# A change to a kernel

A Trainium2 kernel in raw Bass. Each change is traced through the code before it is run; then its result is given, and at the end why.

## The inputs

From the reference program:

~~~python
kernel_name = 'mk_adj_preln_d1_adj_r2_bb32ed'
_drawn_inputs = setup_inputs
def setup_inputs(seed: int=0):
    np.random.seed(seed)
    _w = jnp.asarray
    def _rec_inputs():
        import jax
        import jax.numpy as jnp
        _gk = jax.random.key(seed)
        x = -8.776e-05 + 1 * jax.random.normal(jax.random.fold_in(_gk, 1), (10000, 128), jnp.float32)
        _a = jax.random.bernoulli(jax.random.fold_in(_gk, 2), 0.0016, (10000, 10000))
        _a = jnp.logical_or(_a, jnp.eye(10000, dtype=bool))
        _af = _a.astype(jnp.float32)
        _af = _af * jax.random.uniform(jax.random.fold_in(_gk, 3), (10000, 10000), jnp.float32, 0.05, 1)
        adj = _af
        return (x, adj)
    x, adj = _rec_inputs()
    def _L0_gnn_setup():
        import jax, jax.numpy as jnp
        import numpy as np
        N_USER = 10000
        N_ITEM = 10000
        HID = 128
        key = jax.random.key(seed)
        k1, k2, k3, k4, k5, k6, k7 = jax.random.split(key, 7)
        scale = 1.0 / np.sqrt(HID)
        return {'user_feat': jax.random.normal(k1, (N_USER, HID), dtype=jnp.float32), 'item_feat': jax.random.normal(k2, (N_ITEM, HID), dtype=jnp.float32), 'adj': jax.random.uniform(k3, (N_USER, N_ITEM), dtype=jnp.float32), 'W_item': jax.random.uniform(k4, (HID, HID), dtype=jnp.float32, minval=-scale, maxval=scale), 'b_item': jax.random.uniform(k5, (HID,), dtype=jnp.float32, minval=-scale, maxval=scale), 'W_user': jax.random.uniform(k6, (HID, HID), dtype=jnp.float32, minval=-scale, maxval=scale), 'b_user': jax.random.uniform(k7, (HID,), dtype=jnp.float32, minval=-scale, maxval=scale)}
    _L0_gnn_all = _L0_gnn_setup()
    _L0_gnn_in = {k: v for k, v in _L0_gnn_all.items() if k in ('item_feat', 'W_item', 'b_item', 'W_user', 'b_user')}
    del _L0_gnn_all
    return {'x': x, 'adj': adj, 'L0_gnn_item_feat': _L0_gnn_in['item_feat'], 'L0_gnn_W_item': _L0_gnn_in['W_item'], 'L0_gnn_b_item': _L0_gnn_in['b_item'], 'L0_gnn_W_user': _L0_gnn_in['W_user'], 'L0_gnn_b_user': _L0_gnn_in['b_user']}
def setup_inputs(seed=0):
    import zlib
    import numpy as np
    out = dict(_drawn_inputs(seed))
    spreads = {}
    factors = {}
    for name, (base, spread) in spreads.items():
        noise = np.random.default_rng([zlib.crc32(name.encode()), seed]).standard_normal(out[name].shape)
        drawn = base * np.exp(spread * noise) if base else spread * noise
        out[name] = jnp.asarray(drawn.astype(out[name].dtype))
    for name, factor in factors.items():
        out[name] = (out[name] * factor).astype(out[name].dtype)
    return out
~~~

## The kernel

This version passes the check below.

~~~python
from contextlib import ExitStack
import concourse.bass as bass
from concourse import mybir
P = 128
N_USER = 10000
N_ITEM = 10000
HID = 128
EPS = 1e-5
ACC_BANKS = 4
BANK_PITCH = 512
SLOT_W = ACC_BANKS * BANK_PITCH
BANK_W = 512
GROUP_W = ACC_BANKS * BANK_W
GROUPS = -(-N_USER // GROUP_W)
LAST_BANK_W = N_USER - (GROUPS * ACC_BANKS - 1) * BANK_W
BLOCK = 32
SLICES = HID // BLOCK
UNIT_BLOCKS = BANK_W // BLOCK
GROUP_BLOCKS = GROUP_W // BLOCK
WARM_BLOCKS = P // BLOCK
RING_GAP = 96
CHUNKS = N_ITEM // P
REM = N_ITEM - CHUNKS * P
A_SLOTS = 6
S_SLOTS = 3
LOADS = CHUNKS // A_SLOTS
SPLITS = CHUNKS // S_SLOTS
ROWS_BLOCK = 32
REM_AFTER = 2
TRIO = 3
TRIOS = CHUNKS // TRIO
TRIO_W = TRIO * P
H_BANKS = 2
LEAD = 2
ITEM_SLOTS = 2
PIECE_TRIOS = A_SLOTS // TRIO
PIECES = TRIOS // PIECE_TRIOS
PIECE_W = PIECE_TRIOS * TRIO_W
UNITS = ACC_BANKS
BODY = 12
H_REM_AT = 3 * BODY
REM_AT = H_REM_AT + 4
FREE = 1
SPLIT_TILES = 9
ROWS_AT = 5
PARTS = ACC_BANKS - 1
WARM_FIRST = 5
WARM_THEN = 8
assert 0 < LAST_BANK_W <= BANK_W <= BANK_PITCH and BANK_W % BLOCK == 0 and SLICES * BLOCK == P
assert CHUNKS % S_SLOTS == 0 and CHUNKS % A_SLOTS == 0 and CHUNKS % TRIO == 0 and A_SLOTS % TRIO == 0
assert PIECES * PIECE_TRIOS == TRIOS and PIECES == LOADS
assert REM < ROWS_BLOCK and ACC_BANKS * ROWS_BLOCK <= P
F32 = mybir.dt.float32
F32R = mybir.dt.float32r
ALU = mybir.AluOpType
ACT = mybir.ActivationFunctionType
AX_X = mybir.AxisListType.X
SUM_AT = 14
SUM_EVERY = 2
MEAN_AT = 23
CENTRE_AT = 26
SQUARE_AT = 29
SUM_SQUARES_AT = 30
EVERY = 5
VAR_AT = 48
EPS_AT = 51
SQRT_AT = 54
ROOT_AT = 55
NORM_AT = 57
USER_AT = 59
X_AT = 14
AHEAD = 2
def unit_at(c, at, every):
    k, rest = divmod(c - at, every)
    return k if rest == 0 and 0 <= k < UNITS else None
def bank_w(g, k):
    return LAST_BANK_W if g == GROUPS - 1 and k == ACC_BANKS - 1 else BANK_W
def blocks(g, k):
    return slice(k * UNIT_BLOCKS, k * UNIT_BLOCKS + -(-bank_w(g, k) // BLOCK))
def group_w(g):
    return sum(bank_w(g, k) for k in range(ACC_BANKS))
def graph_layer(nc, adj_tiles, adj_rem, ones_row, item_t, x_slices, x_t, mean_of, w_item_t, b_item_rows, w_user_t, b_user, out_t):
    with ExitStack() as ctx:
        def sb(name, shape, dt=F32):
            return ctx.enter_context(nc.sbuf_tensor(name, shape, dt))
        def sem(name):
            return ctx.enter_context(nc.semaphore(name))
        wi = sb("wi", [P, HID])
        wu = sb("wu", [P, HID])
        bi = sb("bi", [P, HID])
        sb("gap", [P, RING_GAP])
        hi_ring = sb("hi_ring", [P, S_SLOTS, SLOT_W], F32R)
        lo_ring = sb("lo_ring", [P, S_SLOTS, SLOT_W], F32R)
        h_hi = sb("h_hi", [P, CHUNKS, HID], F32R)
        h_lo = sb("h_lo", [P, CHUNKS, HID], F32R)
        a_ring = sb("a_ring", [P, A_SLOTS, SLOT_W])
        a_rem = sb("a_rem", [P, BANK_W])
        h_rem = sb("h_rem", [P, HID])
        items = sb("items", [P, ITEM_SLOTS, PIECE_W])
        items_rem = sb("items_rem", [P, REM])
        h_full = sb("h_full", [P, H_BANKS, TRIO, HID])
        h_full_rem = sb("h_full_rem", [REM, HID])
        spread = sb("spread", [P, P])
        y = sb("y", [P, ACC_BANKS, BANK_W])
        rows = sb("rows", [P, GROUP_BLOCKS, BLOCK])
        normed_t = sb("normed_t", [P, UNIT_BLOCKS, BLOCK])
        squares = normed_t
        stat = sb("stat", [P, 5, GROUP_BLOCKS])
        sums, var, std, inv, root = (stat[:, i, :] for i in range(5))
        banks = [[ctx.enter_context(nc.psum_tensor(f"acc{half}{k}", [P, 512], F32)) for k in range(ACC_BANKS)] for half in range(2)]
        h_banks, h_rem_bank, warm_bank = banks[1][2:4], banks[1][1], banks[1][0]
        def acc_of(g):
            return banks[g % 2]
        def means_of(g):
            return banks[(g + 1) % 2][0][:, 0:GROUP_BLOCKS]
        def variances_of(g):
            return banks[(g + 1) % 2][0][:, GROUP_BLOCKS:2 * GROUP_BLOCKS]
        bias_loaded = sem("bias_loaded")
        w_item_loaded = sem("w_item_loaded")
        user_loaded = sem("user_loaded")
        item_loaded = [sem(f"item_loaded{i}") for i in range(ITEM_SLOTS)]
        item_first_loaded = sem("item_first_loaded")
        item_rem_loaded = sem("item_rem_loaded")
        a_loaded = [sem(f"a_loaded{s}") for s in range(A_SLOTS)]
        part_hi = sem("part_hi")
        part_lo = sem("part_lo")
        rem_loaded = sem("rem_loaded")
        ones_loaded = sem("ones_loaded")
        rows_loaded = [sem(f"rows_loaded{k}") for k in range(UNITS)]
        warm_set = sem("warm_set")
        spread_loaded = sem("spread_loaded")
        h_done = sem("h_done")
        h_summed = sem("h_summed")
        h_hi_set = sem("h_hi_set")
        h_lo_set = sem("h_lo_set")
        h_rem_done = sem("h_rem_done")
        h_rem_summed = sem("h_rem_summed")
        rem_set = sem("rem_set")
        hi_written = sem("hi_written")
        lo_written = [sem(f"lo_written{s}") for s in range(A_SLOTS)]
        chunk_used = [sem(f"chunk_used{s}") for s in range(S_SLOTS)]
        acc_done = sem("acc_done")
        y_ready = [sem(f"y_ready{k}") for k in range(ACC_BANKS)]
        stored = sem("stored")
        last_stored = sem("last_stored")
        rem_used = sem("rem_used")
        chain = sem("chain")
        summed = sem("summed")
        mean_ready = sem("mean_ready")
        centred_ready = sem("centred_ready")
        squares_ready = sem("squares_ready")
        squares_summed = sem("squares_summed")
        variance_done = sem("variance_done")
        var_ready = sem("var_ready")
        std_ready = sem("std_ready")
        root_ready = sem("root_ready")
        normed_ready = sem("normed_ready")
        normed_t_ready = sem("normed_t_ready")
        user_done = sem("user_done")
        x_loaded = sem("x_loaded")
        block = ctx.enter_context(nc.Block())
        @block.sync
        def _(sp):
            def load_piece(piece):
                slot = piece % ITEM_SLOTS
                if piece >= ITEM_SLOTS:
                    sp.wait_ge(h_done, PIECE_TRIOS * (piece - ITEM_SLOTS + 1))
                sp.dma_start(items[:, slot, :], item_t[:, piece * PIECE_W:(piece + 1) * PIECE_W]).then_inc(item_loaded[slot], 16)
            def load_tile(g, c):
                s, turn = c % A_SLOTS, g * LOADS + c // A_SLOTS
                if turn > 0:
                    sp.wait_ge(lo_written[s], turn)
                sp.dma_start(a_ring[:, s, 0:group_w(g)], adj_tiles[g * CHUNKS + c, :, 0:group_w(g)]).then_inc(a_loaded[s], 16)
            def load_rem(g):
                if g > 0:
                    sp.wait_ge(rem_used, g)
                for k in range(ACC_BANKS):
                    row = k * ROWS_BLOCK
                    sp.dma_start(a_rem[row:row + REM, 0:bank_w(g, k)], adj_rem[g * ACC_BANKS + k, :, 0:bank_w(g, k)]).then_inc(rem_loaded, 16)
            def store(k):
                sp.wait_ge(y_ready[k], GROUPS)
                sp.dma_start(out_t[GROUPS - 1, :, k, 0:bank_w(GROUPS - 1, k)], y[:, k, 0:bank_w(GROUPS - 1, k)]).then_inc(last_stored, 16)
            sp.dma_start(items[:, 0, 0:TRIO_W], item_t[:, 0:TRIO_W]).then_inc(item_first_loaded, 16)
            load_tile(0, 0)
            sp.dma_start(items[:, 0, TRIO_W:PIECE_W], item_t[:, TRIO_W:PIECE_W]).then_inc(item_loaded[0], 16)
            load_tile(0, 1)
            load_tile(0, 2)
            load_piece(1)
            for c in range(3, A_SLOTS):
                load_tile(0, c)
            sp.dma_start(items_rem[:, :], item_t[:, CHUNKS * P:N_ITEM]).then_inc(item_rem_loaded, 16)
            sp.dma_start(wu[:, :], w_user_t).then_inc(user_loaded, 16)
            sp.dma_start(spread[:, :], mean_of).then_inc(spread_loaded, 16)
            for k in range(ACC_BANKS):
                row = k * ROWS_BLOCK + REM
                sp.dma_start(h_rem[row:row + 1, :], b_user).then_inc(user_loaded, 16)
                sp.dma_start(a_rem[row:row + 1, :], ones_row).then_inc(ones_loaded, 16)
            for g in range(GROUPS):
                for turn in range(LOADS):
                    if turn == REM_AFTER:
                        load_rem(g)
                    if g == 0 and 1 <= turn < PIECES - 1:
                        load_piece(turn + 1)
                    for s in range(A_SLOTS):
                        if g > 0 or turn > 0:
                            load_tile(g, turn * A_SLOTS + s)
            for k in range(ACC_BANKS):
                store(k)
            sp.wait_ge(last_stored, 16 * ACC_BANKS)
        @block.gpsimd
        def _(pool):
            nc.gpsimd.memset(normed_t[:, 0:WARM_BLOCKS, :], 1.0).then_inc(warm_set, 1)
            def load_rows(g, k):
                pool.dma_start(rows[:, blocks(g, k), :], x_slices[g, :, blocks(g, k), :]).then_inc(rows_loaded[k], 16)
            def load_x(g, k):
                pool.dma_start(y[:, k, 0:bank_w(g, k)], x_t[g, :, k, 0:bank_w(g, k)]).then_inc(x_loaded, 16)
            for g in range(GROUPS):
                if g > 0:
                    for k in range(ACC_BANKS):
                        pool.wait_ge(y_ready[k], g)
                        pool.dma_start(out_t[g - 1, :, k, :], y[:, k, :]).then_inc(stored, 16)
                    pool.wait_ge(stored, g * (16 * ACC_BANKS))
                if g == 0:
                    for k in range(UNITS):
                        pool.wait_ge(hi_written, ROWS_AT + EVERY * k)
                        load_rows(0, k)
                for k in range(UNITS):
                    pool.wait_ge(hi_written, g * CHUNKS + X_AT + k * BODY)
                    load_x(g, k)
                if g + 1 < GROUPS:
                    for k in range(UNITS):
                        pool.wait_ge(normed_t_ready, g * UNITS + k + 1)
                        load_rows(g + 1, k)
        @block.scalar
        def _(act):
            act.dma_start(wi[:, :], w_item_t).then_inc(w_item_loaded, 16)
            act.dma_start(bi[:, :], b_item_rows).then_inc(bias_loaded, 16)
            def tile_there(g, c):
                act.wait_ge(a_loaded[c % A_SLOTS], (g * LOADS + c // A_SLOTS + 1) * 16)
            def slot_free(g, c):
                uses = g * SPLITS + c // S_SLOTS
                if uses > 0:
                    act.wait_ge(chunk_used[c % S_SLOTS], uses)
            def round_hi(g, c):
                s, r = c % A_SLOTS, c % S_SLOTS
                tile_there(g, c)
                slot_free(g, c)
                nc.scalar.copy(hi_ring[:, r, 0:group_w(g)], a_ring[:, s, 0:group_w(g)]).then_inc(hi_written, 1)
            def round_part(c, k):
                s, r = c % A_SLOTS, c % S_SLOTS
                if k == 0:
                    tile_there(0, c)
                    slot_free(0, c)
                cols = slice(k * BANK_W, (k + 1) * BANK_W)
                nc.scalar.copy(hi_ring[:, r, cols], a_ring[:, s, cols]).then_inc(part_hi if k < PARTS else hi_written, 1)
            def h_round_hi(trio):
                act.wait_ge(h_summed, trio + 1)
                nc.scalar.copy(h_hi[:, trio * TRIO:(trio + 1) * TRIO, :], h_full[:, trio % H_BANKS, :, :]).then_inc(h_hi_set, 1)
            def h_rem_round():
                act.wait_ge(h_rem_summed, 1)
                for k in range(ACC_BANKS):
                    row = k * ROWS_BLOCK
                    nc.scalar.copy(h_rem[row:row + REM, :], h_full_rem[:, :]).then_inc(rem_set, 1)
            def square(g, k):
                u, b = g * UNITS + k, blocks(g, k)
                n = b.stop - b.start
                act.wait_ge(centred_ready, u + 1)
                if k > 0:
                    act.wait_ge(squares_summed, u)
                elif g > 0:
                    act.wait_ge(user_done, u)
                nc.scalar.activation(squares[:, 0:n, :], rows[:, b, :], ACT.Square).then_inc(squares_ready, 1)
            def root_of_var(g):
                act.wait_ge(var_ready, g + 1)
                nc.scalar.activation(std, var, ACT.Sqrt).then_inc(std_ready, 1)
            for g in range(GROUPS):
                for c in range(CHUNKS):
                    if g == 0 and c < SPLIT_TILES:
                        for part in range(ACC_BANKS):
                            if c == 0 and part == 0:
                                h_round_hi(0)
                            round_part(c, part)
                    else:
                        round_hi(g, c)
                    if g == 0 and c in (1, 4):
                        h_round_hi(1 if c == 1 else 2)
                    if g == 0 and c % TRIO == 0 and c >= 2 * TRIO and c // TRIO + 1 < TRIOS:
                        h_round_hi(c // TRIO + 1)
                    if g == 0 and c == REM_AT:
                        h_rem_round()
                    k = unit_at(c, SQUARE_AT, EVERY)
                    if k is not None:
                        square(g, k)
                    if c == SQRT_AT:
                        root_of_var(g)
        @block.vector
        def _(dve):
            def subtract_lo(g, c):
                s, r = c % A_SLOTS, c % S_SLOTS
                dve.wait_ge(hi_written, g * CHUNKS + c + 1)
                n = group_w(g)
                nc.vector.tensor_tensor(lo_ring[:, r, 0:n], a_ring[:, s, 0:n], hi_ring[:, r, 0:n], ALU.subtract).then_inc(lo_written[s], 1)
            def subtract_part(c, k):
                s, r = c % A_SLOTS, c % S_SLOTS
                if k < PARTS:
                    dve.wait_ge(part_hi, c * PARTS + k + 1)
                else:
                    dve.wait_ge(hi_written, c + 1)
                cols = slice(k * BANK_W, (k + 1) * BANK_W)
                nc.vector.tensor_tensor(lo_ring[:, r, cols], a_ring[:, s, cols], hi_ring[:, r, cols],
                                        ALU.subtract).then_inc(part_lo if k < PARTS else lo_written[s], 1)
            def h_add_bias(trio):
                dve.wait_ge(h_done, trio + 1)
                nc.vector.tensor_tensor(h_full[:, trio % H_BANKS, :, :],
                                        h_banks[trio % H_BANKS][:, 0:TRIO_W].rearrange("p (c d) -> p c d", d=HID),
                                        bi[:, :].unsqueeze(1).broadcast_to([P, TRIO, HID]), ALU.add).then_inc(h_summed, 1)
            def h_subtract_lo(trio):
                dve.wait_ge(h_hi_set, trio + 1)
                nc.vector.tensor_tensor(h_lo[:, trio * TRIO:(trio + 1) * TRIO, :], h_full[:, trio % H_BANKS, :, :],
                                        h_hi[:, trio * TRIO:(trio + 1) * TRIO, :], ALU.subtract).then_inc(h_lo_set, 1)
            def h_rem_add_bias():
                dve.wait_ge(h_rem_done, 1)
                nc.vector.tensor_tensor(h_full_rem[:, :], h_rem_bank[0:REM, 0:HID], bi[0:REM, :], ALU.add).then_inc(h_rem_summed, 1)
            def sum_rows(g, k):
                b = blocks(g, k)
                dve.wait_ge(rows_loaded[k], 16 * (g + 1))
                nc.vector.reduce_sum(sums[:, b], rows[:, b, :], AX_X).then_inc(summed, 1)
            def wide(b):
                return [P, b.stop - b.start, BLOCK]
            def centre(g, k):
                b = blocks(g, k)
                dve.wait_ge(mean_ready, g + 1)
                nc.vector.tensor_tensor(rows[:, b, :], rows[:, b, :], means_of(g)[:, b].unsqueeze(2).broadcast_to(wide(b)),
                                        ALU.subtract).then_inc(centred_ready, 1)
            def sum_squares(g, k):
                u, b = g * UNITS + k, blocks(g, k)
                n = b.stop - b.start
                dve.wait_ge(squares_ready, u + 1)
                nc.vector.reduce_sum(sums[:, b], squares[:, 0:n, :], AX_X).then_inc(squares_summed, 1)
            def add_eps(g):
                n = blocks(g, UNITS - 1).stop
                dve.wait_ge(variance_done, g + 1)
                nc.vector.tensor_scalar(var[:, 0:n], variances_of(g)[:, 0:n], EPS, None, ALU.add).then_inc(var_ready, 1)
            steps = 4
            def root_step(g):
                dve.wait_ge(std_ready, g + 1)
                nc.vector.reciprocal(inv, std).then_inc(chain, 1)
                dve.wait_ge(chain, g * steps + 1)
                nc.vector.tensor_tensor(root, inv, var, ALU.mult).then_inc(chain, 1)
                dve.wait_ge(chain, g * steps + 2)
                nc.vector.tensor_tensor(inv, root, std, ALU.add).then_inc(chain, 1)
                dve.wait_ge(chain, g * steps + 3)
                nc.vector.tensor_scalar(root, inv, 0.5, None, ALU.mult).then_inc(chain, 1)
                dve.wait_ge(chain, g * steps + 4)
                nc.vector.reciprocal(inv, root).then_inc(root_ready, 1)
            def norm(g, k):
                u, b = g * UNITS + k, blocks(g, k)
                n = b.stop - b.start
                dve.wait_ge(root_ready, g + 1)
                nc.vector.scalar_tensor_tensor(out=rows[:, b, :], in0=rows[:, b, :], scalar=0.0,
                                               in1=inv[:, b].unsqueeze(2).broadcast_to(wide(b)), op0=ALU.max,
                                               op1=ALU.mult).then_inc(normed_ready, 1)
                dve.wait_ge(normed_ready, u + 1)
                if k > 0:
                    dve.wait_ge(user_done, u)
                nc.vector.transpose(normed_t[:, 0:n, :], rows[:, b, :]).then_inc(normed_t_ready, 1)
            def empty(g, k):
                cols = y[:, k, 0:bank_w(g, k)]
                dve.wait_ge(x_loaded, 16 * ACC_BANKS * (g + 1))
                if k < PARTS:
                    dve.wait_ge(acc_done, g * PARTS + k + 1)
                else:
                    dve.wait_ge(chunk_used[(CHUNKS - 1) % S_SLOTS], (g + 1) * SPLITS)
                nc.vector.scalar_tensor_tensor(out=cols, in0=acc_of(g)[k][:, 0:bank_w(g, k)], scalar=0.0, in1=cols,
                                               op0=ALU.max, op1=ALU.add).then_inc(y_ready[k], 1)
            dve.wait_ge(bias_loaded, 16)
            h_add_bias(0)
            for g in range(GROUPS):
                for c in range(CHUNKS):
                    if g == 0 and c < SPLIT_TILES:
                        for part in range(ACC_BANKS):
                            if c == 0 and part == 0:
                                h_subtract_lo(0)
                            subtract_part(c, part)
                            if c == 1 and part == 1:
                                h_add_bias(1)
                    else:
                        subtract_lo(g, c)
                    if g == 0:
                        if c == 2:
                            h_subtract_lo(1)
                        if c == 3:
                            h_add_bias(2)
                        if c == 4:
                            h_subtract_lo(2)
                            h_add_bias(3)
                        if c % TRIO == 0 and c >= 2 * TRIO and c // TRIO + 1 < TRIOS:
                            h_subtract_lo(c // TRIO + 1)
                        if c % TRIO == 1 and c >= 2 * TRIO and c // TRIO + LEAD < TRIOS:
                            h_add_bias(c // TRIO + LEAD)
                        if c == H_REM_AT + 1:
                            h_rem_add_bias()
                    elif c == AHEAD - 1:
                        empty(g - 1, 0)
                        empty(g - 1, 1)
                    elif c == AHEAD:
                        empty(g - 1, 2)
                        empty(g - 1, 3)
                    if c == EPS_AT:
                        add_eps(g)
                    if c == ROOT_AT:
                        root_step(g)
                    for at, every, step in ((SUM_AT, SUM_EVERY, sum_rows), (CENTRE_AT, EVERY, centre),
                                            (SUM_SQUARES_AT, EVERY, sum_squares), (NORM_AT, EVERY, norm)):
                        k = unit_at(c, at, every)
                        if k is not None:
                            step(g, k)
            for k in range(ACC_BANKS):
                empty(GROUPS - 1, k)
        @block.tensor
        def _(pe):
            def warm(times):
                for _ in range(times):
                    warm_in = normed_t[:, 0:WARM_BLOCKS, :].rearrange("p b i -> p (b i)")
                    nc.tensor.matmul(warm_bank[:, 0:P], warm_in, warm_in, start=True, stop=True, skip_group_check=True)
            def h_trio(trio):
                piece, part = divmod(trio, PIECE_TRIOS)
                slot, bank = piece % ITEM_SLOTS, h_banks[trio % H_BANKS]
                if trio == 0:
                    pe.wait_ge(item_first_loaded, 16)
                else:
                    pe.wait_ge(item_loaded[slot], 16 * (piece // ITEM_SLOTS + 1))
                if trio >= H_BANKS:
                    pe.wait_ge(h_summed, trio - H_BANKS + 1)
                for m in range(TRIO):
                    at = part * TRIO_W + m * P
                    last = nc.tensor.matmul(bank[:, m * HID:(m + 1) * HID], items[:, slot, at:at + P], wi[:, :],
                                            start=(m == 0), stop=True, skip_group_check=True)
                last.then_inc(h_done, 1)
            def h_rem_product():
                pe.wait_ge(item_rem_loaded, 16)
                nc.tensor.matmul(h_rem_bank[0:REM, 0:HID], items_rem[:, :], wi[:, :],
                                 start=True, stop=True, skip_group_check=True).then_inc(h_rem_done, 1)
            def mean_product(g):
                n = blocks(g, UNITS - 1).stop
                if g > 0:
                    pe.wait_ge(y_ready[0], g)
                if g == 0:
                    pe.wait_ge(spread_loaded, 16)
                pe.wait_ge(summed, UNITS * (g + 1))
                nc.tensor.matmul(means_of(g)[:, 0:n], spread[:, :], sums[:, 0:n], start=True, stop=True,
                                 skip_group_check=True).then_inc(mean_ready, 1)
            def variance_product(g):
                n = blocks(g, UNITS - 1).stop
                pe.wait_ge(squares_summed, UNITS * (g + 1))
                nc.tensor.matmul(variances_of(g)[:, 0:n], spread[:, :], sums[:, 0:n], start=True, stop=True,
                                 skip_group_check=True).then_inc(variance_done, 1)
            def user_product(g, k):
                if (g, k) == (0, 0):
                    pe.wait_ge(user_loaded, 16 + 16 * ACC_BANKS)
                pe.wait_ge(normed_t_ready, g * UNITS + k + 1)
                columns = normed_t[:, :, :].rearrange("p b i -> p (b i)")[:, 0:bank_w(g, k)]
                nc.tensor.matmul(acc_of(g)[k][:, 0:bank_w(g, k)], wu[:, :], columns, start=False, stop=False,
                                 skip_group_check=True).then_inc(user_done, 1)
            def left_over(g):
                if g == 0:
                    pe.wait_ge(rem_set, ACC_BANKS)
                    pe.wait_ge(ones_loaded, 16 * ACC_BANKS)
                pe.wait_ge(rem_loaded, (g + 1) * (16 * ACC_BANKS))
                for k in range(ACC_BANKS):
                    rows_k = slice(k * ROWS_BLOCK, k * ROWS_BLOCK + REM + 1)
                    last = nc.tensor.matmul(acc_of(g)[k][:, 0:bank_w(g, k)], h_rem[rows_k, :], a_rem[rows_k, 0:bank_w(g, k)],
                                            start=False, stop=False, skip_group_check=True)
                last.then_inc(rem_used, 1)
            def tile(g, c):
                s, r, acc = c % A_SLOTS, c % S_SLOTS, acc_of(g)
                split = g == 0 and c < SPLIT_TILES
                for k in range(ACC_BANKS):
                    if split and k < PARTS:
                        pe.wait_ge(part_hi, c * PARTS + k + 1)
                    elif split or k == 0:
                        pe.wait_ge(hi_written, g * CHUNKS + c + 1)
                    if c == 0 and g > 1:
                        pe.wait_ge(y_ready[k], g - 1)
                    cols = slice(k * BANK_W, k * BANK_W + bank_w(g, k))
                    hi, lo = hi_ring[:, r, cols], lo_ring[:, r, cols]
                    nc.tensor.matmul(acc[k][:, 0:bank_w(g, k)], h_lo[:, c, :], hi, start=(c == 0), stop=False, skip_group_check=True)
                    nc.tensor.matmul(acc[k][:, 0:bank_w(g, k)], h_hi[:, c, :], hi, start=False, stop=False, skip_group_check=True)
                    if split and k < PARTS:
                        pe.wait_ge(part_lo, c * PARTS + k + 1)
                    elif split or k == 0:
                        pe.wait_ge(lo_written[s], g * LOADS + c // A_SLOTS + 1)
                    last = nc.tensor.matmul(acc[k][:, 0:bank_w(g, k)], h_hi[:, c, :], lo, start=False, stop=(c == CHUNKS - 1),
                                            skip_group_check=True)
                    if k == PARTS:
                        last.then_inc(chunk_used[r], 1)
                    elif c == CHUNKS - 1:
                        last.then_inc(acc_done, 1)
            pe.wait_ge(warm_set, 1)
            warm(WARM_FIRST)
            pe.wait_ge(w_item_loaded, 16)
            h_trio(0)
            warm(WARM_THEN)
            for g in range(GROUPS):
                if g > 0:
                    pe.wait_ge(normed_t_ready, g * UNITS)
                if g == 1:
                    pe.wait_ge(h_summed, TRIOS)
                    pe.wait_ge(h_rem_summed, 1)
                for c in range(CHUNKS):
                    if g == 0:
                        if c == 1:
                            h_trio(1)
                        if c in (TRIO, TRIO + 1):
                            h_trio(c - 1)
                        if c % TRIO == 0 and c >= 2 * TRIO and c // TRIO + LEAD < TRIOS:
                            h_trio(c // TRIO + LEAD)
                        if c == H_REM_AT:
                            h_rem_product()
                    if c == MEAN_AT:
                        mean_product(g)
                    if c == VAR_AT:
                        variance_product(g)
                    k = unit_at(c, USER_AT, EVERY)
                    if k is not None:
                        user_product(g, k)
                    if c == REM_AT:
                        left_over(g)
                    if g == 0 and c % TRIO == 0:
                        pe.wait_ge(h_lo_set, c // TRIO + 1)
                    tile(g, c)
def kernel(x, adj, L0_gnn_item_feat, L0_gnn_W_item, L0_gnn_b_item, L0_gnn_W_user, L0_gnn_b_user):
    import numpy as np
    import concourse.bacc as bacc
    from concourse.bass_utils import run_bass_kernel_spmd
    x, adj = np.asarray(x), np.asarray(adj)
    full = CHUNKS * P
    tiles = np.zeros((GROUPS * GROUP_W, CHUNKS, P), np.float32)
    tiles[:N_USER] = adj[:, :full].reshape(N_USER, CHUNKS, P)
    left = np.zeros((GROUPS * GROUP_W, REM), np.float32)
    left[:N_USER] = adj[:, full:]
    x_padded = np.zeros((GROUPS * GROUP_W, HID), np.float32)
    x_padded[:N_USER] = x
    arrays = {
        "adj_tiles": tiles.reshape(GROUPS, GROUP_W, CHUNKS, P).transpose(0, 2, 3, 1).reshape(GROUPS * CHUNKS, P, GROUP_W),
        "adj_rem": left.reshape(GROUPS * ACC_BANKS, BANK_W, REM).transpose(0, 2, 1),
        "ones_row": np.ones((1, BANK_W), np.float32),
        "item_t": np.asarray(L0_gnn_item_feat).T,
        "x_slices": x_padded.reshape(GROUPS, GROUP_BLOCKS, BLOCK, SLICES, BLOCK).transpose(0, 3, 2, 1, 4).reshape(GROUPS, P, GROUP_BLOCKS, BLOCK),
        "x_t": x_padded.reshape(GROUPS, ACC_BANKS, BANK_W, HID).transpose(0, 3, 1, 2),
        "mean_of": np.tile(np.eye(BLOCK, dtype=np.float32) / HID, (SLICES, SLICES)),
        "w_item_t": np.asarray(L0_gnn_W_item).T,
        "b_item_rows": np.tile(np.asarray(L0_gnn_b_item).reshape(1, HID), (P, 1)),
        "w_user_t": np.asarray(L0_gnn_W_user).T,
        "b_user": np.asarray(L0_gnn_b_user).reshape(1, HID),
    }
    nc = bacc.Bacc("TRN2", target_bir_lowering=False, num_devices=1)
    given, args = {}, []
    for name, a in arrays.items():
        a = np.ascontiguousarray(a)
        given[f"in_{name}"] = a
        args.append(nc.dram_tensor(f"in_{name}", a.shape, mybir.dt.from_np(a.dtype), kind="ExternalInput").ap())
    out_t = nc.dram_tensor("out_t", (GROUPS, HID, ACC_BANKS, BANK_W), F32, kind="ExternalOutput").ap()
    graph_layer(nc, *args, out_t)
    r = run_bass_kernel_spmd(nc, [given], core_ids=[0])
    return np.ascontiguousarray(r.results[0]["out_t"].transpose(0, 2, 3, 1).reshape(GROUPS * GROUP_W, HID)[:N_USER])
~~~

## The check

Each version is built for the chip and then run in the instruction-level simulator with its race detector on. The run must end, and the outputs must be finite and agree with the reference within bounds. A version can fail by a data race, a semaphore race, a deadlock, NaN or inf, wrong values, a read of memory that it has not written, or a refusal by the build. The simulator fills memory that was never written with NaN and refuses most reads of bytes that still belong to an earlier tile.

## Change 1, to the kernel above

~~~diff
--- before.py
+++ after.py
@@ -41,11 +41,12 @@
 H_REM_AT = 3 * BODY
 REM_AT = H_REM_AT + 4
 FREE = 1
-SPLIT_TILES = 9
+QUARTERED = 2
+HALVED = 12
 ROWS_AT = 5
 PARTS = ACC_BANKS - 1
 WARM_FIRST = 5
-WARM_THEN = 8
+WARM_THEN = 4
 assert 0 < LAST_BANK_W <= BANK_W <= BANK_PITCH and BANK_W % BLOCK == 0 and SLICES * BLOCK == P
 assert CHUNKS % S_SLOTS == 0 and CHUNKS % A_SLOTS == 0 and CHUNKS % TRIO == 0 and A_SLOTS % TRIO == 0
 assert PIECES * PIECE_TRIOS == TRIOS and PIECES == LOADS
@@ -77,17 +78,23 @@
     return LAST_BANK_W if g == GROUPS - 1 and k == ACC_BANKS - 1 else BANK_W
 def blocks(g, k):
     return slice(k * UNIT_BLOCKS, k * UNIT_BLOCKS + -(-bank_w(g, k) // BLOCK))
+def parts_of(g, c):
+    if g > 0 or c >= QUARTERED + HALVED:
+        return 1
+    return ACC_BANKS if c < QUARTERED else ACC_BANKS // 2
+def parts_before(c):
+    return sum(parts_of(0, i) - 1 for i in range(c))
 def group_w(g):
     return sum(bank_w(g, k) for k in range(ACC_BANKS))
-def graph_layer(nc, adj_tiles, adj_rem, ones_row, item_t, x_slices, x_t, mean_of, w_item_t, b_item_rows, w_user_t, b_user, out_t):
+def graph_layer(nc, adj_tiles, adj_rem, ones_row, item_t, x_slices, x_t, mean_of, w_item_and_bias, w_user_t, b_user, out_t):
     with ExitStack() as ctx:
         def sb(name, shape, dt=F32):
             return ctx.enter_context(nc.sbuf_tensor(name, shape, dt))
         def sem(name):
             return ctx.enter_context(nc.semaphore(name))
-        wi = sb("wi", [P, HID])
+        wi_bi = sb("wi_bi", [P, 2, HID])
+        wi, bi = wi_bi[:, 0, :], wi_bi[:, 1, :]
         wu = sb("wu", [P, HID])
-        bi = sb("bi", [P, HID])
         sb("gap", [P, RING_GAP])
         hi_ring = sb("hi_ring", [P, S_SLOTS, SLOT_W], F32R)
         lo_ring = sb("lo_ring", [P, S_SLOTS, SLOT_W], F32R)
@@ -115,7 +122,6 @@
             return banks[(g + 1) % 2][0][:, 0:GROUP_BLOCKS]
         def variances_of(g):
             return banks[(g + 1) % 2][0][:, GROUP_BLOCKS:2 * GROUP_BLOCKS]
-        bias_loaded = sem("bias_loaded")
         w_item_loaded = sem("w_item_loaded")
         user_loaded = sem("user_loaded")
         item_loaded = [sem(f"item_loaded{i}") for i in range(ITEM_SLOTS)]
@@ -129,6 +135,11 @@
         rows_loaded = [sem(f"rows_loaded{k}") for k in range(UNITS)]
         warm_set = sem("warm_set")
         spread_loaded = sem("spread_loaded")
+        h_first_done = sem("h_first_done")
+        h_first_summed = sem("h_first_summed")
+        h_first_hi_set = sem("h_first_hi_set")
+        h_first_lo_set = sem("h_first_lo_set")
+        a_half_loaded = sem("a_half_loaded")
         h_done = sem("h_done")
         h_summed = sem("h_summed")
         h_hi_set = sem("h_hi_set")
@@ -181,7 +192,9 @@
                 sp.wait_ge(y_ready[k], GROUPS)
                 sp.dma_start(out_t[GROUPS - 1, :, k, 0:bank_w(GROUPS - 1, k)], y[:, k, 0:bank_w(GROUPS - 1, k)]).then_inc(last_stored, 16)
             sp.dma_start(items[:, 0, 0:TRIO_W], item_t[:, 0:TRIO_W]).then_inc(item_first_loaded, 16)
-            load_tile(0, 0)
+            for half, landed in ((0, a_half_loaded), (1, a_loaded[0])):
+                cols = slice(half * GROUP_W // 2, (half + 1) * GROUP_W // 2)
+                sp.dma_start(a_ring[:, 0, cols], adj_tiles[0, :, cols]).then_inc(landed, 16)
             sp.dma_start(items[:, 0, TRIO_W:PIECE_W], item_t[:, TRIO_W:PIECE_W]).then_inc(item_loaded[0], 16)
             load_tile(0, 1)
             load_tile(0, 2)
@@ -233,8 +246,7 @@
                         load_rows(g + 1, k)
         @block.scalar
         def _(act):
-            act.dma_start(wi[:, :], w_item_t).then_inc(w_item_loaded, 16)
-            act.dma_start(bi[:, :], b_item_rows).then_inc(bias_loaded, 16)
+            act.dma_start(wi_bi[:, :, :], w_item_and_bias).then_inc(w_item_loaded, 16)
             def tile_there(g, c):
                 act.wait_ge(a_loaded[c % A_SLOTS], (g * LOADS + c // A_SLOTS + 1) * 16)
             def slot_free(g, c):
@@ -246,14 +258,23 @@
                 tile_there(g, c)
                 slot_free(g, c)
                 nc.scalar.copy(hi_ring[:, r, 0:group_w(g)], a_ring[:, s, 0:group_w(g)]).then_inc(hi_written, 1)
-            def round_part(c, k):
-                s, r = c % A_SLOTS, c % S_SLOTS
-                if k == 0:
+            def round_part(c, part, parts):
+                s, r, w = c % A_SLOTS, c % S_SLOTS, GROUP_W // parts
+                if c == 0 and part < parts // 2:
+                    act.wait_ge(a_half_loaded, 16)
+                elif c == 0 or part == 0:
                     tile_there(0, c)
                     slot_free(0, c)
-                cols = slice(k * BANK_W, (k + 1) * BANK_W)
-                nc.scalar.copy(hi_ring[:, r, cols], a_ring[:, s, cols]).then_inc(part_hi if k < PARTS else hi_written, 1)
+                cols = slice(part * w, (part + 1) * w)
+                nc.scalar.copy(hi_ring[:, r, cols], a_ring[:, s, cols]).then_inc(part_hi if part < parts - 1 else hi_written, 1)
+            def h_first_round_hi():
+                act.wait_ge(h_first_summed, 1)
+                nc.scalar.copy(h_hi[:, 0, :], h_full[:, 0, 0, :]).then_inc(h_first_hi_set, 1)
             def h_round_hi(trio):
+                if trio == 0:
+                    act.wait_ge(h_summed, 1)
+                    nc.scalar.copy(h_hi[:, 1:TRIO, :], h_full[:, 0, 1:TRIO, :]).then_inc(h_hi_set, 1)
+                    return
                 act.wait_ge(h_summed, trio + 1)
                 nc.scalar.copy(h_hi[:, trio * TRIO:(trio + 1) * TRIO, :], h_full[:, trio % H_BANKS, :, :]).then_inc(h_hi_set, 1)
             def h_rem_round():
@@ -275,11 +296,14 @@
                 nc.scalar.activation(std, var, ACT.Sqrt).then_inc(std_ready, 1)
             for g in range(GROUPS):
                 for c in range(CHUNKS):
-                    if g == 0 and c < SPLIT_TILES:
-                        for part in range(ACC_BANKS):
+                    parts = parts_of(g, c)
+                    if parts > 1:
+                        for part in range(parts):
                             if c == 0 and part == 0:
+                                h_first_round_hi()
+                            if c == 0 and part == 2:
                                 h_round_hi(0)
-                            round_part(c, part)
+                            round_part(c, part, parts)
                     else:
                         round_hi(g, c)
                     if g == 0 and c in (1, 4):
@@ -300,22 +324,36 @@
                 dve.wait_ge(hi_written, g * CHUNKS + c + 1)
                 n = group_w(g)
                 nc.vector.tensor_tensor(lo_ring[:, r, 0:n], a_ring[:, s, 0:n], hi_ring[:, r, 0:n], ALU.subtract).then_inc(lo_written[s], 1)
-            def subtract_part(c, k):
-                s, r = c % A_SLOTS, c % S_SLOTS
-                if k < PARTS:
-                    dve.wait_ge(part_hi, c * PARTS + k + 1)
+            def subtract_part(c, part, parts):
+                s, r, w = c % A_SLOTS, c % S_SLOTS, GROUP_W // parts
+                if part < parts - 1:
+                    dve.wait_ge(part_hi, parts_before(c) + part + 1)
                 else:
                     dve.wait_ge(hi_written, c + 1)
-                cols = slice(k * BANK_W, (k + 1) * BANK_W)
+                cols = slice(part * w, (part + 1) * w)
                 nc.vector.tensor_tensor(lo_ring[:, r, cols], a_ring[:, s, cols], hi_ring[:, r, cols],
-                                        ALU.subtract).then_inc(part_lo if k < PARTS else lo_written[s], 1)
+                                        ALU.subtract).then_inc(part_lo if part < parts - 1 else lo_written[s], 1)
+            def h_first_add_bias():
+                dve.wait_ge(h_first_done, 1)
+                nc.vector.tensor_tensor(h_full[:, 0, 0, :], h_banks[0][:, 0:HID], bi, ALU.add).then_inc(h_first_summed, 1)
+            def h_first_subtract_lo():
+                dve.wait_ge(h_first_hi_set, 1)
+                nc.vector.tensor_tensor(h_lo[:, 0, :], h_full[:, 0, 0, :], h_hi[:, 0, :], ALU.subtract).then_inc(h_first_lo_set, 1)
             def h_add_bias(trio):
                 dve.wait_ge(h_done, trio + 1)
+                if trio == 0:
+                    nc.vector.tensor_tensor(h_full[:, 0, 1:TRIO, :], h_banks[0][:, HID:TRIO_W].rearrange("p (c d) -> p c d", d=HID),
+                                            bi.unsqueeze(1).broadcast_to([P, TRIO - 1, HID]), ALU.add).then_inc(h_summed, 1)
+                    return
                 nc.vector.tensor_tensor(h_full[:, trio % H_BANKS, :, :],
                                         h_banks[trio % H_BANKS][:, 0:TRIO_W].rearrange("p (c d) -> p c d", d=HID),
-                                        bi[:, :].unsqueeze(1).broadcast_to([P, TRIO, HID]), ALU.add).then_inc(h_summed, 1)
+                                        bi.unsqueeze(1).broadcast_to([P, TRIO, HID]), ALU.add).then_inc(h_summed, 1)
             def h_subtract_lo(trio):
                 dve.wait_ge(h_hi_set, trio + 1)
+                if trio == 0:
+                    nc.vector.tensor_tensor(h_lo[:, 1:TRIO, :], h_full[:, 0, 1:TRIO, :], h_hi[:, 1:TRIO, :],
+                                            ALU.subtract).then_inc(h_lo_set, 1)
+                    return
                 nc.vector.tensor_tensor(h_lo[:, trio * TRIO:(trio + 1) * TRIO, :], h_full[:, trio % H_BANKS, :, :],
                                         h_hi[:, trio * TRIO:(trio + 1) * TRIO, :], ALU.subtract).then_inc(h_lo_set, 1)
             def h_rem_add_bias():
@@ -373,16 +411,20 @@
                     dve.wait_ge(chunk_used[(CHUNKS - 1) % S_SLOTS], (g + 1) * SPLITS)
                 nc.vector.scalar_tensor_tensor(out=cols, in0=acc_of(g)[k][:, 0:bank_w(g, k)], scalar=0.0, in1=cols,
                                                op0=ALU.max, op1=ALU.add).then_inc(y_ready[k], 1)
-            dve.wait_ge(bias_loaded, 16)
+            dve.wait_ge(w_item_loaded, 16)
+            h_first_add_bias()
             h_add_bias(0)
             for g in range(GROUPS):
                 for c in range(CHUNKS):
-                    if g == 0 and c < SPLIT_TILES:
-                        for part in range(ACC_BANKS):
+                    parts = parts_of(g, c)
+                    if parts > 1:
+                        for part in range(parts):
                             if c == 0 and part == 0:
+                                h_first_subtract_lo()
+                            if c == 0 and part == 3:
                                 h_subtract_lo(0)
-                            subtract_part(c, part)
-                            if c == 1 and part == 1:
+                            subtract_part(c, part, parts)
+                            if c == 1 and part == parts // 2 - 1:
                                 h_add_bias(1)
                     else:
                         subtract_lo(g, c)
@@ -434,12 +476,14 @@
                     pe.wait_ge(h_summed, trio - H_BANKS + 1)
                 for m in range(TRIO):
                     at = part * TRIO_W + m * P
-                    last = nc.tensor.matmul(bank[:, m * HID:(m + 1) * HID], items[:, slot, at:at + P], wi[:, :],
+                    last = nc.tensor.matmul(bank[:, m * HID:(m + 1) * HID], items[:, slot, at:at + P], wi,
                                             start=(m == 0), stop=True, skip_group_check=True)
+                    if trio == 0 and m == 0:
+                        last.then_inc(h_first_done, 1)
                 last.then_inc(h_done, 1)
             def h_rem_product():
                 pe.wait_ge(item_rem_loaded, 16)
-                nc.tensor.matmul(h_rem_bank[0:REM, 0:HID], items_rem[:, :], wi[:, :],
+                nc.tensor.matmul(h_rem_bank[0:REM, 0:HID], items_rem[:, :], wi,
                                  start=True, stop=True, skip_group_check=True).then_inc(h_rem_done, 1)
             def mean_product(g):
                 n = blocks(g, UNITS - 1).stop
@@ -474,11 +518,12 @@
                 last.then_inc(rem_used, 1)
             def tile(g, c):
                 s, r, acc = c % A_SLOTS, c % S_SLOTS, acc_of(g)
-                split = g == 0 and c < SPLIT_TILES
+                parts = parts_of(g, c)
                 for k in range(ACC_BANKS):
-                    if split and k < PARTS:
-                        pe.wait_ge(part_hi, c * PARTS + k + 1)
-                    elif split or k == 0:
+                    part, within = divmod(k, ACC_BANKS // parts)
+                    if within == 0 and part < parts - 1:
+                        pe.wait_ge(part_hi, parts_before(c) + part + 1)
+                    elif within == 0:
                         pe.wait_ge(hi_written, g * CHUNKS + c + 1)
                     if c == 0 and g > 1:
                         pe.wait_ge(y_ready[k], g - 1)
@@ -486,9 +531,9 @@
                     hi, lo = hi_ring[:, r, cols], lo_ring[:, r, cols]
                     nc.tensor.matmul(acc[k][:, 0:bank_w(g, k)], h_lo[:, c, :], hi, start=(c == 0), stop=False, skip_group_check=True)
                     nc.tensor.matmul(acc[k][:, 0:bank_w(g, k)], h_hi[:, c, :], hi, start=False, stop=False, skip_group_check=True)
-                    if split and k < PARTS:
-                        pe.wait_ge(part_lo, c * PARTS + k + 1)
-                    elif split or k == 0:
+                    if within == 0 and part < parts - 1:
+                        pe.wait_ge(part_lo, parts_before(c) + part + 1)
+                    elif within == 0:
                         pe.wait_ge(lo_written[s], g * LOADS + c // A_SLOTS + 1)
                     last = nc.tensor.matmul(acc[k][:, 0:bank_w(g, k)], h_hi[:, c, :], lo, start=False, stop=(c == CHUNKS - 1),
                                             skip_group_check=True)
@@ -526,7 +571,9 @@
                         user_product(g, k)
                     if c == REM_AT:
                         left_over(g)
-                    if g == 0 and c % TRIO == 0:
+                    if g == 0 and c == 0:
+                        pe.wait_ge(h_first_lo_set, 1)
+                    elif g == 0 and (c == 1 or c % TRIO == 0):
                         pe.wait_ge(h_lo_set, c // TRIO + 1)
                     tile(g, c)
 def kernel(x, adj, L0_gnn_item_feat, L0_gnn_W_item, L0_gnn_b_item, L0_gnn_W_user, L0_gnn_b_user):
@@ -549,8 +596,7 @@
         "x_slices": x_padded.reshape(GROUPS, GROUP_BLOCKS, BLOCK, SLICES, BLOCK).transpose(0, 3, 2, 1, 4).reshape(GROUPS, P, GROUP_BLOCKS, BLOCK),
         "x_t": x_padded.reshape(GROUPS, ACC_BANKS, BANK_W, HID).transpose(0, 3, 1, 2),
         "mean_of": np.tile(np.eye(BLOCK, dtype=np.float32) / HID, (SLICES, SLICES)),
-        "w_item_t": np.asarray(L0_gnn_W_item).T,
-        "b_item_rows": np.tile(np.asarray(L0_gnn_b_item).reshape(1, HID), (P, 1)),
+        "w_item_and_bias": np.stack([np.asarray(L0_gnn_W_item).T, np.tile(np.asarray(L0_gnn_b_item).reshape(1, HID), (P, 1))], axis=1),
         "w_user_t": np.asarray(L0_gnn_W_user).T,
         "b_user": np.asarray(L0_gnn_b_user).reshape(1, HID),
     }
~~~

### Trace

1. Hunks in order.
 - `SPLIT_TILES` becomes `QUARTERED = 2`, `HALVED = 12`; `WARM_THEN` goes from 8 to 4.
 - New `parts_of` and `parts_before`.
 - `wi` and `bi` become views of `wi_bi [P, 2, HID]`, and `bias_loaded` goes.
 - Five semaphores are new: `h_first_done`, `h_first_summed`, `h_first_hi_set`, `h_first_lo_set`, `a_half_loaded`.
 - Tile 0 is loaded into `a_ring` slot 0 as two halves.
 - The scalar queue gets one combined load, a new `round_part`, `h_first_round_hi`, and a shortened `h_round_hi(0)`.
 - The vector queue gets a new `subtract_part`, `h_first_add_bias`, `h_first_subtract_lo`, and trio-0 forms of two helpers.
 - The tensor queue increments `h_first_done` at `m == 0` of trio 0; `tile` uses parts; the h waits change at c = 0 and c = 1.
 - The host stacks weights and bias.

2. Combined weights. `np.stack([...], axis=1)` of two (128, 128) arrays gives (128, 2, 128), which matches `wi_bi[:, :, :]`. Index 0 is the transposed weight and index 1 the bias rows, the same order as `wi, bi`. The tensor queue waits `w_item_loaded` at 16 before `h_trio(0)`, and the vector queue waits the same value before its first use of `bi`. That one DMA covers both halves, so dropping `bias_loaded` loses nothing. `wi_bi` holds 1024 bytes per partition, as `wi` and `bi` did together.

3. Counts for the parts. `parts_of(0, c)` is 4 for c = 0, 1, then 2 for c = 2..13, then 1. `parts_before` gives 0, 3, 6, 7, ..., 17 at c = 13, and 18 afterwards. The scalar queue raises `part_hi` three times in each of tiles 0 and 1 and once in each of tiles 2 to 13, total 18. At c = 1, part 2, the consumer waits for 3 + 2 + 1 = 6, which is exactly the sixth increment. At c = 13, part 0, the wait is 18, the last. `part_lo` runs the same way on the vector queue. The final part raises `hi_written` and `lo_written[s]` once per tile, so those later totals are unchanged.

4. Does `tile` read a column before its part is ready? With two parts, `divmod(k, 2)` gives within = 0 at k = 0 and k = 2; part 0 covers columns 0:1024, which are banks 0 and 1, and part 1 covers 1024:2048. With one part, only k = 0 waits, on the full tile. With four, every k waits. Each read lies inside the columns just waited for.

5. The two half loads of slot 0. The first raises `a_half_loaded` to 16 and the second `a_loaded[0]` to 16. `round_part(0, 0)` and `(0, 1)` read columns 0:1024 after `a_half_loaded`; parts 2 and 3 call `tile_there(0, 0)`, which waits for 16 on `a_loaded[0]`. Tile 6 reloads slot 0 after `lo_written[0]` reaches 1, by which time all four parts have been subtracted. Its `tile_there` then wants 32. Separate semaphores keep the halves distinguishable.

6. Could the start-up chain lock? Scalar: `h_first_round_hi`, parts 0 and 1, `h_round_hi(0)`, parts 2 and 3. Vector: `h_first_add_bias`, `h_add_bias(0)`, `h_first_subtract_lo`, parts 0 to 2, `h_subtract_lo(0)`, part 3. Tensor: `h_trio(0)`, four warm matmuls, `h_first_lo_set`, tile 0, `h_trio(1)`, `h_lo_set` at 1, tile 1. `h_add_bias(1)` waits for `h_done` at 2, which needs tile 0 finished and `item_loaded[0]` at 16, and all four of tile 0's parts precede it on the vector queue. Every wait points at earlier work, so no cycle closes.

7. Who writes `h_hi` and `h_lo` chunk 0? The first-chunk helpers do, from `h_full[:, 0, 0, :]`; chunks 1 and 2 come from the trio-0 branches. Tile 0 reads chunk 0 after `h_first_lo_set`, whose producer itself waited for `h_first_hi_set`. Tile 1 waits for `h_lo_set` at 1, and tile 2 follows it on the same queue. `h_add_bias(2)` overwrites slot 0 of `h_full` only after `h_done` reaches 3, raised at c = 3 after that wait, so the earlier readers are finished.

8. PSUM during trio 0. The tensor loop is `for m in range(TRIO)`, writing `bank[:, m * HID:(m + 1) * HID]` with `bank = h_banks[0]`, i.e. `banks[1][2]`: columns 0:128, 128:256 and 256:384 of a single 512-column fp32 tensor, one 2 KiB bank. The m = 0 matmul now carries `last.then_inc(h_first_done, 1)`; the m = 2 matmul still carries `h_done`. No wait lies between m = 0 and m = 1.

9. What does the vector queue do on that signal? `dve.wait_ge(h_first_done, 1)` and then a `tensor_tensor` reading `h_banks[0][:, 0:HID]`. That read is ordered after m = 0 only. Matmuls m = 1 and m = 2 write columns 128:384 of the same bank, over all 128 partitions and so all four quadrants, with nothing ordering them against the read. The bytes are disjoint; is that enough? The Trainium skill's PSUM page says it is not: a TensorE write and a VectorE read in one bank and quadrant at once raise `PSUM_COLLISION`, even on disjoint columns, and guarding must go by bank × quadrant.

10. Does any other line push the read past m = 2? The other vector wait ahead of it is `w_item_loaded`, which the tensor queue passed before m = 0. `h_done` is waited for only later, in `h_add_bias(0)`. In the other direction, the tensor queue waits for nothing from `h_first_summed` until `h_first_lo_set`, after all of trio 0 and the warm matmuls. So two fp32 matmuls into that bank are issued directly behind m = 0 while the vector read is released by it. The overlap is the purpose of the early signal and occurs on practically any schedule. Before the change the vector read waited for `h_done`, after the last write.

11. Remaining places. `h_add_bias(0)` reads columns 128:384 after `h_done`, which is ordered. `h_trio(2)` reuses that bank after `h_summed` reaches 1, which follows `h_first_add_bias` on the in-order vector queue. The warm matmuls write `banks[1][0]`, another bank. The five new semaphores stay below the 256 on the core, of which some are reserved.

12. Weighing: counts, loads, liveness and data sources close. The one fault is the vector read of `h_banks[0]`, released after m = 0 while m = 1 and m = 2 write the same bank unordered. It is met at the very start of the run, before any output value could go wrong. The forecast is a PSUM bank conflict reported as a data race.

Verdict before the run: it fails with a data race (chance of passing: 10 in 100).

### Result

The version failed with a data race.

~~~text
PsumBankConflict: PSUM bank conflict (core 0): DVE READ(acc12) and the earlier PE WRITE(acc12) both use PSUM bank 6, partitions 0-31, and nothing orders them: the earlier instruction is PE instruction #8 and engine DVE is only synchronized with PE instructions through #6.
Prior Instruction I-3610 :  PE Matmult out=[dt.float32@acc12_set+256:[[512, 128], [1, 128]]] in=[dt.float32@wi_bi_set:[[256, 128], [1, 128]], dt.float32@items_set+256:[[1536, 128], [1, 128]]] start_tensor_calc=False stop_tensor_calc=True tile_size=(128, 128) tile_position=(0, 0)  update:S[h_done]++1
Current Instruction I-2338 : DVE TensorTensor wait:S[h_first_done]>=1 out=[dt.float32@h_full_set:[[768, 128], [1, 128]]] in=[dt.float32@acc12_set:[[512, 128], [1, 128]], dt.float32@wi_bi_set+128:[[256, 128], [1, 128]]] op=AluOpType.add  update:S[h_first_summed]++1
~~~

## Trying a fix

Steps 8 to 10 found it: PE instruction #8 is the m = 2 matmul at `acc12` column 256, raising `h_done`; `h_first_done` covers only #6, m = 0. Chunk 0 needs its own bank: `h_rem_bank` is idle until `H_REM_AT`, and m = 1 must then start `h_banks[0]`.

~~~diff
--- before.py
+++ after.py
@@ -336,5 +336,5 @@
             def h_first_add_bias():
                 dve.wait_ge(h_first_done, 1)
-                nc.vector.tensor_tensor(h_full[:, 0, 0, :], h_banks[0][:, 0:HID], bi, ALU.add).then_inc(h_first_summed, 1)
+                nc.vector.tensor_tensor(h_full[:, 0, 0, :], h_rem_bank[:, 0:HID], bi, ALU.add).then_inc(h_first_summed, 1)
             def h_first_subtract_lo():
                 dve.wait_ge(h_first_hi_set, 1)
@@ -477,6 +477,7 @@
                 for m in range(TRIO):
                     at = part * TRIO_W + m * P
-                    last = nc.tensor.matmul(bank[:, m * HID:(m + 1) * HID], items[:, slot, at:at + P], wi,
-                                            start=(m == 0), stop=True, skip_group_check=True)
+                    target = h_rem_bank if trio == 0 and m == 0 else bank
+                    last = nc.tensor.matmul(target[:, m * HID:(m + 1) * HID], items[:, slot, at:at + P], wi,
+                                            start=(m == 0 or (trio == 0 and m == 1)), stop=True, skip_group_check=True)
                     if trio == 0 and m == 0:
                         last.then_inc(h_first_done, 1)
~~~

The early read now uses `banks[1][1]`, while m = 1 and m = 2 write `banks[1][2]` and the warm matmuls `banks[1][0]`. `h_rem_product` reuses the first bank at c = 36, after `h_first_lo_set` has ordered the read. The new start at m = 1 clears the bits before both remaining products. Neither semaphore counts nor space change. What remains is a fault the early stop concealed, but the other steps' counts and waits close on recount. Chance of passing: 91 in 100.

The patched version passed the check.

The patched version passed, so the run bears out the cause and shows no second fault behind it; it was not run on a chip. The patch cures the fault: the early read and the two later products now use different banks. The early signal and the first-chunk path stay, and no wait is added. The bank move was not run without the second `start`, so the run does not prove that `start` needed; by the Trainium skill's PSUM page, without it m = 1 and m = 2 would add onto old data wherever the bank's written-bits were still set.

## Why change 1 failed

The deciding rule is on the Trainium skill's PSUM page: two engines are kept apart by bank and quadrant, not by bytes. Before the change the only vector read of trio 0 waited for `h_done`, raised after the last write.

A chip could be harmed too (not run) if the read and a later matmul meet in time, which nothing in change 1 prevents: the page measures `PSUM_COLLISION` and wrong read data for such overlaps, even at disjoint columns.

The trace in hindsight. The forecast was right, and steps 8 to 10 decided it. Only the words "occurs on practically any schedule" in step 10 go further than the code and the message show: nothing orders the two accesses, but whether they meet in time was not measured. The recounts in step 3 hold: `parts_before` gives 0, 3, 6, 7 and 17 at c = 13; `part_hi` totals 3 + 3 + 12 = 18; the wait at c = 1, part 2 is 6.

The pass of the patched version fits what steps 2 to 7 closed: the combined load, the part counts, the half loads and the start-up chain stand in it unchanged.

To carry over. When a change signals a reader after the first of several matmuls into one PSUM bank, check whether the later matmuls still write that bank and quadrant: disjoint columns do not make an early, unordered read by VectorE or ScalarE safe.
